# Graph attention layer followed by a top-2 mixture of eight experts

A Trainium2 kernel in raw Bass, and a series of changes to it. Each change is traced through the code, then its result is given.

The kernel normalises 2048 rows of 256 values, runs a masked graph attention over 16 row tiles, adds the result to `x`, and then sends every row through two of eight experts. In the attention part the vector engine masks `adj` tiles and forms `z`, the scalar and Pool engines apply the leaky ReLU and the exponential, and the tensor engine transposes the probabilities and multiplies them as rounded high and low parts. In the expert part Pool gathers rows from `xn2_dram` by indirect DMA into two `x_rows` slots, the tensor engine runs two layers for each of 23 tiles of 256 slots, and Pool adds the weighted results into `out`. The five engines run separate programs, and counting semaphores such as `z_ready`, `turned`, `pt_lo_ready` and `rows_in` order the reuse of SBUF buffers and PSUM banks. The eight PSUM banks carry one set of names in the attention part and another in the expert part.

## The inputs

The reference program's inputs, by name, type and shape:

~~~text
x: float32 [2048, 256]
adj: float32 [2048, 2048]
L0_gnn_W: float32 [512, 256]
L0_gnn_a_w: float32 [256]
L0_gnn_a_b: float32 []
L0_gnn_fc_w: float32 [256, 256]
L0_gnn_fc_b: float32 [256]
L0_ffn_Wg: float32 [256, 8]
L0_ffn_bg: float32 [8]
L0_ffn_W1: float32 [8, 256, 1024]
L0_ffn_b1: float32 [8, 1024]
L0_ffn_W2: float32 [8, 1024, 256]
L0_ffn_b2: float32 [8, 256]
~~~

## The kernel

This version passes the check below. Parts that the changes do not touch are left out, as marked.

~~~python
from contextlib import ExitStack
import concourse.bass as bass
from concourse import mybir
F32 = mybir.dt.float32
F32R = mybir.dt.float32r
I32 = mybir.dt.int32
ALU = mybir.AluOpType
ACT = mybir.ActivationFunctionType
AXIS = mybir.AxisListType.X
P = 128
SLOPE = 0.2
MASKED = -9000000000000000.0
LN_EPS = 1e-05
GATE_EPS = 0.01
BANK = 512
def graph_attention_experts(nc, x, adj, gnn_w, a_w, a_b, fc_w, fc_b, gate_w, gate_b, w1, b1, w2, b2, out):
    N, D = x.shape
    E, _, FF = w1.shape
    T = N // P
    DB = D // P
    FB = FF // P
    QUADS = N // BANK
    JQ = BANK // P
    TOPK = 2
    PAIRS = TOPK * N
    TILE = 2 * P
    PAIR_TILES = (PAIRS - E) // TILE + E
    SLOTS = 2 * PAIR_TILES
    TE = T * E
    NO_TOKEN = 2.0 * N
    HBANKS = FB // 2
    B2K = 32 + E
    CONSTS = 8
    assert D == 256 and N == 2048 and FB == 8 and TE == P
    ctx = ExitStack()
    with ctx:
        def sb(name, shape, dt=F32):
            return ctx.enter_context(nc.sbuf_tensor(name, shape, dt))
        def sem(name):
            return ctx.enter_context(nc.semaphore(name))
# ... lines 41 to 78 left out
        def at(name, offset, shape, dt=F32):
            return nc.alloc_sbuf_tensor_at(name, shape, dt, offset=base + offset)
        K = 1024
        w1_sb = at("w1_sb", 0, [P, E, DB, FF])
        LOW = E * DB * FF * 4
        w2_sb = at("w2_sb", LOW, [P, E, FB, D])
        A = LOW + E * FB * D * 4
        B, C, X, Z = A + 16 * K, A + 32 * K, A + 48 * K, A + 64 * K
# ... lines 87 to 111 left out
        def routing(name, shape, dt=F32):
            size = 4
            for n in shape[1:]:
                size *= n
            offset = rt[0]
            rt[0] = offset + (size + 31) // 32 * 32
            assert rt[0] <= X
            return at(name, offset, shape, dt)
# ... lines 120 to 159 left out
        x_rows = at("x_rows", Z, [P, 2, 2, D])
        bank = [ctx.enter_context(nc.psum_tensor(f"bank{i}", [P, BANK], F32)) for i in range(8)]
        turn_bank, attn_bank, wide_bank = bank[0:4], bank[4:6], bank[6:8]
        h_bank, y_bank, xt_bank = bank[0:4], bank[4:6], bank[6:8]
        xn2_dram = nc.dram_tensor("xn2_dram", [N, D], F32).ap()
        x_in = sem("x_in"); small_in = sem("small_in"); late_in = sem("late_in")
        adj_in = [sem("adj_in0"), sem("adj_in1")]
        w1_in = sem("w1_in"); w2_in = sem("w2_in"); xn2_out = sem("xn2_out"); out_init = sem("out_init")
        rows_in = [sem("rows_in0"), sem("rows_in1")]; added = sem("added")
        consts = sem("consts"); pool_step = sem("pool_step")
        proj_step = sem("proj_step"); c_ready = sem("c_ready")
        ln_var = sem("ln_var"); ln_std = sem("ln_std"); ln_step = sem("ln_step"); ln_done = sem("ln_done"); xn_ready = sem("xn_ready")
        xt_turned = sem("xt_turned"); xt_even = sem("xt_even"); xt_odd = sem("xt_odd")
        s2_psum = sem("s2_psum"); s2_ready = sem("s2_ready")
        v_psum = sem("v_psum"); v_added = sem("v_added"); v_hi_ready = sem("v_hi_ready"); v_ready = sem("v_ready")
        b1_turned = sem("b1_turned"); b1_ready = sem("b1_ready")
        s1_ready = sem("s1_ready"); s1_raw = sem("s1_raw")
        mask_ready = sem("mask_ready"); z_ready = sem("z_ready"); relu_ready = sem("relu_ready")
        e_max_ready = sem("e_max_ready"); e_ready = sem("e_ready"); probs_ready = sem("probs_ready")
        turned = sem("turned"); pt_hi_ready = sem("pt_hi_ready"); pt_lo_ready = sem("pt_lo_ready")
        attn_psum = sem("attn_psum"); rcp_ready = sem("rcp_ready"); x1_ready = sem("x1_ready")
        logits_psum = sem("logits_psum"); route = sem("route"); exp_ready = sem("exp_ready")
        logits_shifted = sem("logits_shifted"); weights_ready = sem("weights_ready")
        chosen_ready = sem("chosen_ready"); totals_psum = sem("totals_psum"); totals_ready = sem("totals_ready")
        position_psum = sem("position_psum"); onehots = sem("onehots"); slots_psum = sem("slots_psum")
        neg_max_ready = sem("neg_max_ready"); b2_zero = sem("b2_zero"); b2_hi = sem("b2_hi"); b2_lo = sem("b2_lo")
        b2_selected = sem("b2_selected"); routed_b1 = sem("routed_b1")
        tables = sem("tables"); experts_known = sem("experts_known"); xn2_ready = sem("xn2_ready")
        pool_passed = sem("pool_passed")
        gather_cols = sem("gather_cols"); add_cols = sem("add_cols")
        xt_psum = sem("xt_psum"); x_hi_ready = sem("x_hi_ready"); x_lo_ready = sem("x_lo_ready")
        w1_hi_ready = sem("w1_hi_ready"); w1_lo_ready = sem("w1_lo_ready")
        w2_hi_ready = sem("w2_hi_ready"); w2_lo_ready = sem("w2_lo_ready")
        h_psum = sem("h_psum"); h_full_ready = sem("h_full_ready")
        h_hi_ready = sem("h_hi_ready"); h_lo_ready = sem("h_lo_ready"); h_used = sem("h_used")
        y_ready = sem("y_ready")
        adj_tiles = adj.rearrange("(t p) j -> p t j", p=P)
# ... lines 197 to 201 left out
        XG = 4
        SMALL = 5
        LATE = 5
        def per_expert(ap, n=T):
            return ap.unsqueeze(2).to_broadcast([P, n, E])
        block = ctx.enter_context(nc.Block())
        @block.sync
        def _(sp):
            for g in range(XG):
                ts = slice(g * T // XG, (g + 1) * T // XG)
                sp.dma_start(x_sb[:, ts, :], x_tiles[:, ts, :]).then_inc(x_in, 16)
            sp.dma_start(gnn_ws[:, :, :], gnn_w.rearrange("(b p) f -> p b f", p=P)).then_inc(small_in, 16)
            sp.dma_start(aw_rows[:, :], a_w.unsqueeze(0).to_broadcast([P, D])).then_inc(small_in, 16)
            sp.dma_start(fcb_rows[:, :], fc_b.unsqueeze(0).to_broadcast([P, D])).then_inc(small_in, 16)
            sp.dma_start(fc_ext[:, :, 0:D], fc_w.rearrange("(b p) f -> p b f", p=P)).then_inc(small_in, 16)
            sp.dma_start(ab_col[:, :], a_b.unsqueeze(0).to_broadcast([P, 1])).then_inc(small_in, 16)
            for t in range(2):
                sp.dma_start(adj_sb[:, t, :], adj_tiles[:, t, :]).then_inc(adj_in[t], 16)
            sp.dma_start(b1_raw[:, :], b1.rearrange("e (b p) -> (e b) p", p=P)).then_inc(late_in, 16)
            sp.wait_ge(b2_zero, 1)
            sp.dma_start(b2_rows[0:E, :], b2).then_inc(late_in, 16)
            sp.dma_start(b2_rows[32:B2K, :], b2).then_inc(late_in, 16)
            sp.dma_start(gate_ws[:, :, :], gate_w.rearrange("(b p) e -> p b e", p=P)).then_inc(late_in, 16)
            sp.dma_start(gate_bs[:, :], gate_b.unsqueeze(0).to_broadcast([P, E])).then_inc(late_in, 16)
            def load_w1(t, e, half):
                sp.dma_start(w1_sb[:, e, half, :], w1_view[:, e, half, :]).then_inc(w1_in, 16)
            with sp.Fori(0, T // 2 - 1) as k:
                for par in range(2):
                    sp.wait_ge(z_ready, 2 * k + par + 1)
                    sp.dma_start(adj_sb[:, par, :], adj_tiles[:, bass.ds(2 * k + par + 2, 1), :])\
                        .then_inc(adj_in[par], 16)
                    sp.dma_start(w1_sb[:, bass.ds(k, 1), par, :], w1_view[:, bass.ds(k, 1), par, :])\
                        .then_inc(w1_in, 16)
            for half in range(DB):
                sp.dma_start(w1_sb[:, E - 1, half, :], w1_view[:, E - 1, half, :]).then_inc(w1_in, 16)
            for g in range(XG):
                ts = slice(g * T // XG, (g + 1) * T // XG)
                sp.wait_ge(x1_ready, (g + 1) * T // XG)
                sp.dma_start(out_tiles[:, ts, :], x_sb[:, ts, :]).then_inc(out_init, 16)
            sp.wait_ge(attn_psum, T)
            sp.wait_ge(e_ready, T)
            sp.wait_ge(z_ready, T)
            for e in range(E):
                sp.dma_start(w2_sb[:, e, :, :], w2_view[:, e, :, :]).then_inc(w2_in, 16)
            for g in range(XG):
                ts = slice(g * T // XG, (g + 1) * T // XG)
                sp.wait_ge(xn2_ready, (g + 1) * T // XG)
                sp.dma_start(xn2_tiles[:, ts, :], xn2[:, ts, :]).then_inc(xn2_out, 16)
            sp.wait_ge(out_init, 16 * XG)
            sp.wait_ge(added, 32 * PAIR_TILES)
        @block.gpsimd
        def _(pool):
            steps = [0]
            def after(instruction):
                instruction.then_inc(pool_step, 1)
                steps[0] += 1
                pool.wait_ge(pool_step, steps[0])
            pool.memset(ident[:, :], 0.0).then_inc(pool_step, 1)
            pool.memset(ones[:, :], 1.0).then_inc(pool_step, 1)
# ... lines 261 to 266 left out
            pool.iota(column[:, :], [[1, P]], base=0, channel_multiplier=0,
                      allow_small_or_imprecise_dtypes=True).then_inc(consts, 1)
            pool.iota(token[:, :], [[P, T]], base=1, channel_multiplier=1,
                      allow_small_or_imprecise_dtypes=True).then_inc(consts, 1)
            pool.iota(expert_id[:, :], [[1, E]], base=0, channel_multiplier=0,
                      allow_small_or_imprecise_dtypes=True).then_inc(consts, 1)
            pool.iota(tile_limits[:, :], [[TILE, E]], base=0, channel_multiplier=0,
                      allow_small_or_imprecise_dtypes=True).then_inc(consts, 1)
            pool.iota(row_expert[:, :], [[0, 1]], base=0, channel_multiplier=1,
                      allow_small_or_imprecise_dtypes=True).then_inc(consts, 1)
            pool.memset(minus_one[:, :], -1.0).then_inc(consts, 1)
            pool.memset(b2_rows[:, :], 0.0).then_inc(b2_zero, 1)
            pool.wait_ge(consts, CONSTS)
            def leaky(t, par):
                pool.wait_ge(relu_ready, 2 * t + 1)
                pool.tensor_tensor(e_max[:, par:par + 1], z_max[:, par:par + 1],
                                   relu_max[:, par:par + 1], ALU.add).then_inc(e_max_ready, 1)
                pool.wait_ge(e_max_ready, t + 1)
                pool.tensor_tensor(neg_max[:, par:par + 1], e_max[:, par:par + 1], minus_one[:, :], ALU.mult)\
                    .then_inc(neg_max_ready, 1)
                pool.wait_ge(relu_ready, 2 * t + 2)
                pool.tensor_tensor(z[:, par, :], z[:, par, :], relu_part[:, :], ALU.add).then_inc(e_ready, 1)
            with pool.Fori(0, T // 2) as k:
                for par in range(2):
                    leaky(2 * k + par, par)
            pool.wait_ge(tables, 3)
            pool.wait_ge(slots_psum, 1)
            def gather(t, par):
                pool.tensor_copy(gather_now[:, par, :], gather_idx[:, bass.ds(2 * t, 2)]).then_inc(gather_cols, 1)
                pool.wait_ge(xn2_out, 16 * XG)
                pool.wait_ge(gather_cols, t + 1)
                pool.sem_inc(pool_passed, 1)
                for h in range(2):
                    pool.indirect_dma_start(
                        out=x_rows[:, par, h, :], out_offset=None, in_=xn2_dram,
                        in_offset=bass.IndirectOffsetOnAxis(ap=gather_now[:, par, h:h + 1], axis=0))\
                        .then_inc(rows_in[par], 16)
            def add(t, par):
                pool.tensor_copy(add_now[:, par, :], add_idx[:, bass.ds(2 * t, 2)]).then_inc(add_cols, 1)
                pool.wait_ge(add_cols, t + 1)
                pool.wait_ge(y_ready, 2 * t + 2)
                for h in range(2):
                    pool.wait_ge(out_init, 16 * XG)
                    if not (isinstance(t, int) and t == 0 and h == 0):
                        pool.wait_ge(added, 32 * t + 16 * h)
                        pool.sem_inc(pool_passed, 1)
                    pool.indirect_dma_start(
                        out=out, out_offset=bass.IndirectOffsetOnAxis(ap=add_now[:, par, h:h + 1], axis=0),
                        in_=y_sb[:, par, h, :], in_offset=None, bounds_check=N - 1, oob_is_err=False,
                        compute_op=ALU.add).then_inc(added, 16)
            def step(t, par):
                if not isinstance(t, int) or t + 3 < PAIR_TILES:
                    if not isinstance(t, int) or t + 3 >= 2:
                        pool.wait_ge(xt_psum, t + 2)
                    gather(t + 3, 1 - par)
                if not isinstance(t, int) or t >= 1:
                    add(t - 1, 1 - par)
# ... lines 324 to 333 left out
        def evict_turned(eng, stage, unit, copy, done, dst):
            g, b = unit // DB, unit % DB
            eng.wait_ge(xt_turned, stage * DB * QUADS + unit + 1)
            copy(dst[:, b, g * BANK:(g + 1) * BANK], turn_bank[unit % 4][:, :]).then_inc(done, 1)
        @block.scalar
        def _(act):
            def copy(dst, src):
                return act.activation(dst, src, ACT.Copy)
            def square_root(stage):
                act.wait_ge(ln_var, stage + 1)
                act.activation(spread[:, :], newton[:, :], ACT.Sqrt).then_inc(ln_std, 1)
            def relu(t, par):
                if not isinstance(t, int) or t > 0:
                    act.wait_ge(e_ready, t)
                act.wait_ge(z_ready, t + 1)
                act.activation(relu_max[:, par:par + 1], z_max[:, par:par + 1], ACT.Relu,
                               scale=(1 - SLOPE) / SLOPE, bias=s1_pos[:, bass.ds(t, 1)]).then_inc(relu_ready, 1)
                act.activation(relu_part[:, :], z[:, par, :], ACT.Relu, scale=(1 - SLOPE) / SLOPE,
                               bias=s1_pos[:, bass.ds(t, 1)]).then_inc(relu_ready, 1)
            def exponent(t, par):
                act.wait_ge(e_ready, t + 1)
                act.wait_ge(neg_max_ready, t + 1)
                if not isinstance(t, int) or t > 1:
                    act.wait_ge(turned, 4 * t - 4)
                act.activation(probs[:, par, :], z[:, par, :], ACT.Exp, bias=neg_max[:, par:par + 1],
                               accum_out=row_sum[:, bass.ds(t, 1)]).then_inc(probs_ready, 1)
            def round_turned(t, q):
                act.wait_ge(turned, 4 * t + q + 1)
                copy(pt_hi[:, q, :], turn_bank[q][:, :]).then_inc(pt_hi_ready, 1)
            def attention(t, par):
                last = isinstance(t, int)
                if not last or t + 1 < T:
                    exponent(t + 1, 1 - par)
                round_turned(t, 0)
                round_turned(t, 1)
                if not last or t + 2 < T:
                    relu(t + 2, par)
                round_turned(t, 2)
                round_turned(t, 3)
# ... lines 373 to 400 left out
            act.wait_ge(b1_turned, 1)
            copy(b1_cols[:, :], wide_bank[1][:, 0:E * FB]).then_inc(b1_ready, 1)
            act.wait_ge(tables, 3)
            act.wait_ge(experts_known, 1)
            act.wait_ge(w1_in, 16 * DB * E)
            act.wait_ge(b1_ready, 1)
            def expert_of(t):
                return act.value_load(tile_expert[0:1, bass.ds(t, 1)], min_val=0, max_val=E - 1)
            def round_w1(t, c, e):
                cols = slice(c * FF // 2, (c + 1) * FF // 2)
                if not isinstance(t, int) or t > 0:
                    act.wait_ge(h_psum, 4 * t + 2 * c - 2)
                copy(w1_hi[:, :, cols].unsqueeze(1), w1_sb[:, bass.ds(e, 1), :, cols]).then_inc(w1_hi_ready, 1)
            def round_w2(t, c, e):
                rows = slice(c * FB // 2, (c + 1) * FB // 2)
                if not isinstance(t, int) or t > 0:
                    act.wait_ge(h_used, 4 * t + 2 * c - 2)
                copy(w2_hi[:, rows, :].unsqueeze(1), w2_sb[:, bass.ds(e, 1), rows, :]).then_inc(w2_hi_ready, 1)
            def round_x(t, par):
                act.wait_ge(xt_psum, t + 1)
                if not isinstance(t, int) or t > 1:
                    act.wait_ge(h_psum, 4 * t - 4)
                copy(xt_hi[:, par, :, :], xt_bank[par][:, :].rearrange("p (b n) -> p b n", b=DB))\
                    .then_inc(x_hi_ready, 1)
            def bias_relu(t, b, e):
                act.wait_ge(h_psum, 4 * t + b + 1)
                if not (isinstance(t, int) and t == 0 and b < 2):
                    act.wait_ge(h_lo_ready, 4 * t + b - 1)
                for i in range(2):
                    fb = 2 * b + i
                    act.activation(h_full[:, b % 2, i * TILE:(i + 1) * TILE], h_bank[b][:, i * TILE:(i + 1) * TILE],
                                   ACT.Relu, bias=b1_cols[:, bass.ds(e * FB + fb, 1)])\
                        .then_inc(h_full_ready, 1)
            def weigh(t, par):
                act.wait_ge(h_used, 4 * t + 4)
                if not isinstance(t, int) or t > 1:
                    act.wait_ge(added, 32 * t - 32)
                for h in range(2):
                    act.activation(y_sb[:, par, h, :], y_bank[h][:, 0:D], ACT.Copy,
                                   scale=slot_weight[:, bass.ds(2 * t + h, 1)]).then_inc(y_ready, 1)
            def step(t, par):
                static = isinstance(t, int)
                if not static or t >= 1:
                    weigh(t - 1, 1 - par)
                if not static or 0 <= t < PAIR_TILES:
                    if static and t == 0:
                        act.wait_ge(w2_in, 16 * E)
                    e = expert_of(t)
                    round_w2(t, 0, e)
                    round_w2(t, 1, e)
                hidden = not static or 0 <= t + 1 < PAIR_TILES
                ahead = not static or t + 2 < PAIR_TILES
                e_next = expert_of(t + 1) if hidden else None
                e_ahead = expert_of(t + 2) if ahead else None
                if hidden:
                    bias_relu(t + 1, 0, e_next)
                if ahead:
                    round_w1(t + 2, 0, e_ahead)
                if hidden:
                    bias_relu(t + 1, 1, e_next)
                if ahead:
                    round_w1(t + 2, 1, e_ahead)
                    round_x(t + 2, par)
                if hidden:
                    bias_relu(t + 1, 2, e_next)
                    bias_relu(t + 1, 3, e_next)
# ... lines 467 to 475 left out
        def _(vec):
            steps = [0]
            def after(instruction):
                instruction.then_inc(route, 1)
                steps[0] += 1
                vec.wait_ge(route, steps[0])
            def layer_norm(stage, dst):
# ... lines 483 to 490 left out
                vec.wait_ge(ln_done, (stage + 1) * T)
                vec.tensor_scalar(newton[:, :], moments[:, :, 1], LN_EPS, None, ALU.add).then_inc(ln_var, 1)
                vec.wait_ge(ln_std, stage + 1)
                after(vec.reciprocal(rstd[:, :], spread[:, :]))
                after(vec.tensor_tensor(spread[:, :], rstd[:, :], rstd[:, :], ALU.mult))
                after(vec.tensor_tensor(spread[:, :], spread[:, :], newton[:, :], ALU.mult))
                after(vec.tensor_scalar(spread[:, :], spread[:, :], -0.5, 1.5, ALU.mult, ALU.add))
                after(vec.tensor_tensor(rstd[:, :], rstd[:, :], spread[:, :], ALU.mult))
                for t in range(T):
                    vec.tensor_scalar(dst[:, t, :], x_sb[:, t, :], moments[:, t, 0:1], rstd[:, t:t + 1],
                                      ALU.subtract, ALU.mult).then_inc(xn2_ready if stage else xn_ready, 1)
            vec.wait_ge(small_in, 16 * SMALL)
            for b in range(2 * DB):
                dst = fc_ext[:, b, D:D + 1] if b < DB else c2_cols[:, b - DB:b - DB + 1]
                vec.tensor_tensor_reduce(products[:, b, :], gnn_ws[:, b, :], aw_rows[:, :], 1.0, 0.0,
                                         ALU.mult, ALU.add, dst).then_inc(proj_step, 1)
            vec.wait_ge(proj_step, 2 * DB)
            vec.wait_ge(consts, CONSTS)
            for b in range(DB):
                vec.tensor_scalar(c2_wide[:, b, :], ones[:, :], c2_cols[:, b:b + 1], None, ALU.mult)\
                    .then_inc(c_ready, 1)
            after(vec.tensor_reduce(same_expert[:, :], ident[:, :].rearrange("p (t e) -> p e t", e=E), AXIS, ALU.add))
            after(vec.tensor_tensor(earlier[:, :, :], below[:, :].rearrange("p (t e) -> p t e", e=E),
                                    same_expert[:, :].unsqueeze(1).to_broadcast([P, T, E]), ALU.mult))
            layer_norm(0, xn)
            for unit in range(1, DB * QUADS, 2):
# ... lines 517 to 528 left out
            vec.wait_ge(v_added, 2 * T)
            vec.tensor_scalar(s1_pos[:, :], s1[:, :], 1 - SLOPE, None, ALU.mult).then_inc(s1_ready, 1)
            vec.wait_ge(late_in, 16 * LATE)
            vec.tensor_copy(b2_parts[:, :], b2_rows[:, :]).then_inc(b2_hi, 1)
# ... lines 533 to 535 left out
            def mask(t, par, turn):
                vec.wait_ge(adj_in[par], 16 * turn + 16)
                vec.tensor_scalar(adj_sb[:, par, :], adj_sb[:, par, :], 0.0, MASKED, ALU.is_le, ALU.mult)\
                    .then_inc(mask_ready, 1)
            def masked(t):
                vec.wait_ge(mask_ready, t + 1)
                if not isinstance(t, int) or t > 1:
                    vec.wait_ge(probs_ready, t - 1)
            def spread_s2(t, par):
                vec.tensor_tensor_reduce(z[:, par, :], adj_sb[:, par, :], s2_rows[:, :], 1.0, -3.0e38,
                                         ALU.add, ALU.max, z_max[:, par:par + 1]).then_inc(z_ready, 1)
            def rest_turned(t, q):
                vec.wait_ge(pt_hi_ready, 4 * t + q + 1)
                vec.tensor_tensor(pt_lo[:, q, :], turn_bank[q][:, :], pt_hi[:, q, :].bitcast(F32), ALU.subtract)\
                    .then_inc(pt_lo_ready, 1)
            def finish_rows(t, par):
                vec.wait_ge(probs_ready, t + 1)
                vec.reciprocal(row_rcp[:, bass.ds(t, 1)], row_sum[:, bass.ds(t, 1)]).then_inc(rcp_ready, 1)
                vec.wait_ge(attn_psum, t + 1)
                vec.wait_ge(rcp_ready, t + 1)
                vec.scalar_tensor_tensor(x_sb[:, bass.ds(t, 1), :], attn_bank[par][:, 0:D].unsqueeze(1),
                                         row_rcp[:, bass.ds(t, 1)], x_sb[:, bass.ds(t, 1), :],
                                         ALU.mult, ALU.add).then_inc(x1_ready, 1)
            def attention(t, par, half):
                static = isinstance(t, int)
                if not static or t > 0:
                    finish_rows(t - 1, 1 - par)
                ahead = not static or t + 3 < T
                rest_turned(t, 0)
                if ahead:
                    mask(t + 3, 1 - par, half + (3 + par) // 2)
                    masked(t + 3)
                rest_turned(t, 1)
                if ahead:
                    spread_s2(t + 3, 1 - par)
                rest_turned(t, 2)
                rest_turned(t, 3)
            vec.wait_ge(s2_ready, QUADS)
            for t in range(3):
                mask(t, t % 2, t // 2)
                masked(t)
                spread_s2(t, t % 2)
            for t in range(0, 2):
                attention(t, t % 2, 0)
            with vec.Fori(1, T // 2 - 2) as k:
                for par in range(2):
                    attention(2 * k + par, par, k)
            for t in range(T - 4, T):
                attention(t, t % 2, t // 2)
            finish_rows(T - 1, 1)
            vec.wait_ge(x1_ready, T)
            layer_norm(1, xn2)
            for unit in range(1, DB * QUADS, 2):
                evict_turned(vec, 1, unit, vec.tensor_copy, xt_odd, xn2_t)
            def grid(ap, axis):
                return ap.unsqueeze(axis).to_broadcast([P, T, E])
# ... lines 592 to 599 left out
            after(vec.reciprocal(norm[:, :], norm[:, :]))
            after(vec.tensor_tensor(gates[:, :, :], gates2[:, :, :], grid(norm[:, :], 2), ALU.mult))
            def choose(k, src, hot):
                after(vec.tensor_reduce(top[:, k, :], src, AXIS, ALU.max))
                after(vec.tensor_tensor(cand[:, :, :], src, grid(top[:, k, :], 2), ALU.is_equal))
                after(vec.scalar_tensor_tensor(cand[:, :, :], cand[:, :, :], -float(E), grid(expert_id[:, :], 1),
                                               ALU.mult, ALU.add))
                after(vec.tensor_reduce(top_id[:, k, :], cand[:, :, :], AXIS, ALU.min))
                after(vec.tensor_scalar(top_id[:, k, :], top_id[:, k, :], float(E), None, ALU.add))
                after(vec.tensor_tensor(hot, grid(expert_id[:, :], 1), grid(top_id[:, k, :], 2), ALU.is_equal))
            choose(0, gates[:, :, :], first[:, :, :])
            after(vec.scalar_tensor_tensor(gates2[:, :, :], first[:, :, :], -2.0, gates[:, :, :], ALU.mult, ALU.add))
            choose(1, gates2[:, :, :], second[:, :, :])
            vec.tensor_tensor(chosen[:, :, :], first[:, :, :], second[:, :, :], ALU.add).then_inc(chosen_ready, 1)
            after(vec.tensor_tensor(norm[:, :], top[:, 0, :], top[:, 1, :], ALU.add))
            after(vec.tensor_scalar(norm[:, :], norm[:, :], GATE_EPS, None, ALU.add))
            after(vec.reciprocal(norm[:, :], norm[:, :]))
            after(vec.tensor_tensor(top_w[:, :, :], top[:, :, :],
                                    norm[:, :].unsqueeze(1).to_broadcast([P, TOPK, T]), ALU.mult))
            vec.wait_ge(position_psum, 1)
            after(vec.tensor_copy(tiles_end[:, :], attn_bank[1][:, TE:TE + E]))
            after(vec.tensor_tensor(cmp[:, :, :], tiles_end[:, :].unsqueeze(2).to_broadcast([P, E, E]),
                                    tile_limits[:, :].unsqueeze(1).to_broadcast([P, E, E]), ALU.is_gt))
            after(vec.tensor_reduce(tiles_of[:, :], cmp[:, :, :], AXIS, ALU.add))
            after(vec.tensor_tensor_scan(tiles_end[:, :], ones[:, 0:E], tiles_of[:, :], 0.0, ALU.mult, ALU.add))
            after(vec.tensor_tensor(base_pos[:, :], tiles_end[:, :], tiles_of[:, :], ALU.subtract))
            after(vec.tensor_scalar(base_pos[:, :], base_pos[:, :], float(TILE), None, ALU.mult))
            after(vec.tensor_tensor(position[:, :, :], attn_bank[1][:, 0:TE].rearrange("p (t e) -> p t e", e=E),
                                    grid(base_pos[:, :], 1), ALU.add))
            for k, hot in ((0, first), (1, second)):
                after(vec.tensor_tensor(picked[:, :, :], position[:, :, :], hot[:, :, :], ALU.mult))
                after(vec.tensor_reduce(pos[:, k, :], picked[:, :, :], AXIS, ALU.add))
            after(vec.tensor_copy(pos_int[:, :, :], pos[:, :, :]))
            after(vec.tensor_scalar(part_int[:, 0, :, :], pos_int[:, :, :], P - 1, None, ALU.bitwise_and))
            after(vec.tensor_scalar(part_int[:, 1, :, :], pos_int[:, :, :], P.bit_length() - 1, None,
                                    ALU.logical_shift_right))
            after(vec.tensor_copy(part[:, :, :, :], part_int[:, :, :, :]))
            kt = TOPK * T
            def pairs(ap, n):
                return ap.rearrange("p k t -> p (k t)").unsqueeze(2).to_broadcast([P, kt, n])
# ... lines 640 to 644 left out
            for k in range(TOPK):
                vec.tensor_tensor(slot_vals[:, k * T:(k + 1) * T, 0, :], in_slot[:, k * T:(k + 1) * T, :],
                                  token[:, :].unsqueeze(2).to_broadcast([P, T, SLOTS]), ALU.mult)\
                    .then_inc(onehots, 1)
            vec.tensor_tensor(slot_vals[:, :, 1, :], in_slot[:, :, :], pairs(top_w[:, :, :], SLOTS), ALU.mult)\
                .then_inc(onehots, 1)
            after(vec.tensor_tensor(ended[:, :, :],
# ... lines 652 to 654 left out
            after(vec.tensor_reduce(ended_sum[:, :], ended[:, :, :], AXIS, ALU.add))
            after(vec.tensor_scalar(row_expert[32:64, :], row_expert[32:64, :], -32.0, None, ALU.add))
            after(vec.tensor_scalar(b2_choice[:, :], ended_sum[0:B2K, :], row_expert[0:B2K, :], None, ALU.is_equal))
            vec.tensor_copy(tile_expert[:, :], ended_sum[0:1, :]).then_inc(experts_known, 1)
            vec.wait_ge(slots_psum, 1)
# ... lines 660 to 662 left out
            vec.tensor_copy(gather_idx[:, :], gather_f[:, :]).then_inc(tables, 1)
            after(vec.tensor_scalar(slot_empty[:, :], slot_token[:, :], 0.0, NO_TOKEN, ALU.is_equal, ALU.mult))
            vec.scalar_tensor_tensor(add_idx[:, :], slot_token[:, :], -1.0, slot_empty[:, :], ALU.add, ALU.add)\
                .then_inc(tables, 1)
            vec.wait_ge(experts_known, 1)
            def expert_of(t):
                return vec.value_load(tile_expert[0:1, bass.ds(t, 1)], min_val=0, max_val=E - 1)
            def rest_w1(t, c, e):
                cols = slice(c * FF // 2, (c + 1) * FF // 2)
                vec.wait_ge(w1_hi_ready, 2 * t + c + 1)
                vec.tensor_tensor(w1_lo[:, :, cols].unsqueeze(1), w1_sb[:, bass.ds(e, 1), :, cols],
                                  w1_hi[:, :, cols].bitcast(F32).unsqueeze(1), ALU.subtract).then_inc(w1_lo_ready, 1)
            def rest_w2(t, c, e):
                rows = slice(c * FB // 2, (c + 1) * FB // 2)
                vec.wait_ge(w2_hi_ready, 2 * t + c + 1)
                vec.tensor_tensor(w2_lo[:, rows, :].unsqueeze(1), w2_sb[:, bass.ds(e, 1), rows, :],
                                  w2_hi[:, rows, :].bitcast(F32).unsqueeze(1), ALU.subtract).then_inc(w2_lo_ready, 1)
            def rest_x(t, par):
                vec.wait_ge(x_hi_ready, t + 1)
                vec.tensor_tensor(xt_lo[:, par, :, :], xt_bank[par][:, :].rearrange("p (b n) -> p b n", b=DB),
                                  xt_hi[:, par, :, :].bitcast(F32), ALU.subtract).then_inc(x_lo_ready, 1)
            def split_hidden(t, b):
                hi = h_hi[:, 2 * b:2 * b + 2, :]
                full = h_full[:, b % 2, :].rearrange("p (i n) -> p i n", i=2)
                vec.wait_ge(h_full_ready, 8 * t + 2 * b + 2)
                if not isinstance(t, int) or t > 0:
                    vec.wait_ge(h_used, 4 * t + b - 3)
                vec.tensor_copy(hi, full).then_inc(h_hi_ready, 1)
                vec.wait_ge(h_hi_ready, 4 * t + b + 1)
                vec.tensor_tensor(h_lo[:, 2 * b:2 * b + 2, :], full, hi.bitcast(F32), ALU.subtract)\
                    .then_inc(h_lo_ready, 1)
            def select_bias(t):
                if not isinstance(t, int) or t > 0:
                    vec.wait_ge(h_used, 4 * t)
                vec.tensor_scalar(b2_select[:, :], ones[0:B2K, :], b2_choice[:, bass.ds(t, 1)], None, ALU.mult)\
                    .then_inc(b2_selected, 1)
            def step(t, par):
                static = isinstance(t, int)
                if not static or 0 <= t < PAIR_TILES:
                    select_bias(t)
                    e = expert_of(t)
                    rest_w2(t, 0, e)
                    rest_w2(t, 1, e)
                hidden = not static or 0 <= t + 1 < PAIR_TILES
                ahead = not static or t + 2 < PAIR_TILES
                e_ahead = expert_of(t + 2) if ahead else None
                if ahead:
                    rest_w1(t + 2, 0, e_ahead)
                if hidden:
                    split_hidden(t + 1, 0)
                if ahead:
                    rest_w1(t + 2, 1, e_ahead)
                    rest_x(t + 2, par)
                if hidden:
                    split_hidden(t + 1, 1)
                    split_hidden(t + 1, 2)
                    split_hidden(t + 1, 3)
# ... lines 720 to 727 left out
        def _(pe):
            def turn_rows(stage, src):
                for unit in range(DB * QUADS):
                    g, b = unit // DB, unit % DB
                    pe.wait_ge(xn2_ready if stage else xn_ready, 4 * g + 4)
                    if unit >= 4:
                        pe.wait_ge(xt_odd if b else xt_even, stage * QUADS + unit // 2 - 1)
                    for j in range(JQ):
                        mm = pe.transpose(turn_bank[unit % 4][:, j * P:(j + 1) * P],
                                          src[:, JQ * g + j, b * P:(b + 1) * P], ident[:, :])
                    mm.then_inc(xt_turned, 1)
            pe.wait_ge(consts, CONSTS)
            turn_rows(0, xn)
            pe.wait_ge(xt_even, QUADS)
            pe.wait_ge(xt_odd, QUADS)
            pe.wait_ge(c_ready, DB)
            for c in range(QUADS):
                if c >= 2:
                    pe.wait_ge(s2_ready, c - 1)
                for b in range(DB):
                    mm = pe.matmul(wide_bank[c % 2][:, :], c2_wide[:, b, :], xn_t[:, b, c * BANK:(c + 1) * BANK],
                                   start=(b == 0), stop=(b == DB - 1))
                mm.then_inc(s2_psum, 1)
            for t in range(T):
                if t >= 2:
                    pe.wait_ge(v_added, 2 * t - 2)
                for b in range(DB):
                    mm = pe.matmul(attn_bank[t % 2][:, 0:D + 1], xn_t[:, b, t * P:(t + 1) * P], fc_ext[:, b, :],
                                   start=(b == 0), stop=(b == DB - 1))
                mm.then_inc(v_psum, 1)
            def turn(t, par, q):
                if q == 0:
                    pe.wait_ge(probs_ready, t + 1)
                if not isinstance(t, int) or t > 0:
                    pe.wait_ge(pt_lo_ready, 4 * t + q - 3)
                for j in range(JQ):
                    c = (JQ * q + j) * P
                    mm = pe.transpose(turn_bank[q][:, j * P:(j + 1) * P], probs[:, par, c:c + P], ident[:, :])
                mm.then_inc(turned, 1)
            def attend(t, par, q):
                if q == 0 and (not isinstance(t, int) or t > 1):
                    pe.wait_ge(x1_ready, t - 1)
                pe.wait_ge(pt_lo_ready, 4 * t + q + 1)
                for j in range(JQ):
                    block_j = JQ * q + j
                    cols = slice(j * P, (j + 1) * P)
                    passes = ((pt_hi, v_hi), (pt_hi, v_lo), (pt_lo, v_hi))
                    for n, (left, right) in enumerate(passes):
                        mm = pe.matmul(attn_bank[par][:, 0:D], left[:, q, cols], right[:, block_j, :],
                                       start=(block_j == 0 and n == 0), stop=(block_j == T - 1 and n == 2))
                if q == QUADS - 1:
                    mm.then_inc(attn_psum, 1)
            def attention(t, par):
                for q in range(QUADS):
                    attend(t, par, q)
                    if not isinstance(t, int) or t + 1 < T:
                        turn(t + 1, 1 - par, q)
# ... lines 785 to 819 left out
            def turn_x(t, par, half):
                pe.wait_ge(rows_in[par], 32 * half + 32)
                if not isinstance(t, int) or t > 1:
                    pe.wait_ge(x_lo_ready, t - 1)
                for b in range(DB):
                    for h in range(2):
                        mm = pe.transpose(xt_bank[par][:, b * TILE + h * P:b * TILE + (h + 1) * P],
                                          x_rows[:, par, h, b * P:(b + 1) * P], ident[:, :])
                mm.then_inc(xt_psum, 1)
# ... lines 829 to 843 left out
            def second_layer(t):
                if not isinstance(t, int) or t > 0:
                    pe.wait_ge(y_ready, 2 * t)
                pe.wait_ge(b2_selected, t + 1)
                for h in range(2):
                    pe.matmul(y_bank[h][:, 0:D], b2_select[:, :], b2_parts[:, :], start=True, stop=False)
                for b in range(HBANKS):
                    pe.wait_ge(h_lo_ready, 4 * t + b + 1)
                    if b % 2 == 0:
                        pe.wait_ge(w2_lo_ready, 2 * t + b // 2 + 1)
                    for fb in (2 * b, 2 * b + 1):
                        for h in range(2):
                            rows = slice(h * P, (h + 1) * P)
                            for left, right in ((h_hi, w2_hi), (h_hi, w2_lo), (h_lo, w2_hi)):
                                mm = pe.matmul(y_bank[h][:, 0:D], left[:, fb, rows], right[:, fb, :], start=False,
                                               stop=(fb == FB - 1 and left is h_lo))
                    mm.then_inc(h_used, 1)
            def step(t, par, half):
                static = isinstance(t, int)
                if not static or t + 2 < PAIR_TILES:
                    turn_x(t + 2, par, half + 1)
                if not static or 0 <= t + 1 < PAIR_TILES:
                    first_layer(t + 1, 1 - par)
                if not static or t >= 0:
                    second_layer(t)
            pe.wait_ge(b2_lo, 1)
            pe.wait_ge(b1_ready, 1)
            for t in range(-2, 2):
                step(t, t % 2, t // 2)
            with pe.Fori(1, PAIR_TILES // 2 - 1) as k:
                for par in range(2):
                    step(2 * k + par, par, k)
            for t in range(2 * (PAIR_TILES // 2 - 1), PAIR_TILES):
                step(t, t % 2, t // 2)
_INS = ["x", "adj", "L0_gnn_W", "L0_gnn_a_w", "L0_gnn_a_b", "L0_gnn_fc_w", "L0_gnn_fc_b", "L0_ffn_Wg",
        "L0_ffn_bg", "L0_ffn_W1", "L0_ffn_b1", "L0_ffn_W2", "L0_ffn_b2"]
def kernel(**inputs):
    import numpy as np
    import concourse.bacc as bacc
    from concourse.bass_utils import run_bass_kernel_spmd
    nc = bacc.Bacc("TRN2", target_bir_lowering=False, num_devices=1)
    arrays, args = {}, []
    for name in _INS:
        a = np.ascontiguousarray(inputs[name]).reshape(np.shape(inputs[name]) or (1,))
        arrays[name] = a
        args.append(nc.dram_tensor(name, a.shape, mybir.dt.from_np(a.dtype), kind="ExternalInput").ap())
    shape = arrays["x"].shape
    args.append(nc.dram_tensor("out", shape, F32, kind="ExternalOutput").ap())
# ... lines 892 to 894 left out
~~~

## The check

Each version is built for the chip and then run in the instruction-level simulator with its race detector on. The run must end, and the outputs must be finite and agree with the reference within bounds. A version can fail by a data race (a PSUM bank conflict among them), a semaphore race, a deadlock, NaN or inf, wrong values, a read of memory that it has not written, or a refusal by the build. The simulator fills memory that was never written with NaN and refuses most reads of bytes that still belong to an earlier tile.

## Change 1, to the kernel above

~~~diff
--- before.py
+++ after.py
@@ -295,7 +295,6 @@
                 pool.tensor_copy(gather_now[:, par, :], gather_idx[:, bass.ds(2 * t, 2)]).then_inc(gather_cols, 1)
                 pool.wait_ge(xn2_out, 16 * XG)
                 pool.wait_ge(gather_cols, t + 1)
-                pool.sem_inc(pool_passed, 1)
                 for h in range(2):
                     pool.indirect_dma_start(
                         out=x_rows[:, par, h, :], out_offset=None, in_=xn2_dram,
~~~

The change removes the `pool_passed` increment that `gather` makes between its waits and its two indirect DMAs. Two things are to be checked: whether every wait on `pool_passed` can still be met by the increments that remain, and whether both indirect DMAs in `gather` are still held until the waits on `xn2_out` and `gather_cols` have passed.

`pool_passed` is declared once and stands in `pool.sem_inc(pool_passed, 1)` in `gather` and in `add`, and no printed line waits on it. The line in `gather` runs before the two DMAs are issued, so it announces no landed row. The waits behind a gather take other counts. Each DMA adds 16 to `rows_in[par]`, and `turn_x` holds `pe.wait_ge(rows_in[par], 32 * half + 32)`. A slot of `x_rows` is reused behind `pool.wait_ge(xt_psum, t + 2)`, raised by the transposes of tile `t + 1`, which has the parity of tile `t + 3`. A lower `pool_passed` holds none of these back.

Between the copy into `gather_now` and the loop over `h` stand `pool.wait_ge(xn2_out, 16 * XG)` and `pool.wait_ge(gather_cols, t + 1)`. Four stores add 16 each, which makes 64, and each copy adds 1. The Trainium skill's page "DMA: Bandwidth & Descriptors" states that a semaphore wait happens on the issuing sequencer before dispatch. Both DMAs follow both waits in Pool's program, so each finds its indices written and `xn2_dram` stored.

Verdict: it passes the check.

Result: the version passed the check.

## Change 2, to the kernel above

~~~diff
--- before.py
+++ after.py
@@ -756,8 +756,8 @@
                                    start=(b == 0), stop=(b == DB - 1))
                 mm.then_inc(v_psum, 1)
             def turn(t, par, q):
-                if q == 0:
-                    pe.wait_ge(probs_ready, t + 1)
+                if q % 2 == 0:
+                    pe.wait_ge(probs_ready, 2 * t + q // 2 + 1)
                 if not isinstance(t, int) or t > 0:
                     pe.wait_ge(pt_lo_ready, 4 * t + q - 3)
                 for j in range(JQ):
~~~

The change makes `turn` wait on `probs_ready` at `q` 0 and 2 instead of at `q` 0 alone, with a target of `2 * t + q // 2 + 1`. Two things are to be checked: whether `exponent` increments `probs_ready` often enough to reach each target, and whether those increments can arrive without themselves depending on the transposes that `turn` holds back.

`exponent` increments `probs_ready` once for each row tile, so `exponent(t)` brings it to `t + 1`, and 16 tiles bring it to 16. The new targets are `2 * t + 1` at `q` 0 and `2 * t + 2` at `q` 2, which reach 32 for tile 15. The total is too small, and the order of the engines stops the kernel long before that.

The scalar engine's `attention(t, par)` runs `exponent(t + 1, 1 - par)` first and its four `round_turned` calls after it. `turn` for tile 0 needs counts 1 and 2, which `exponent` gives for tiles 0 and 1. For tile 1, quarter 0 needs 3, given by `exponent` of tile 2 at the head of `attention(1)`. Quarters 0 and 1 then raise `turned` to 6.

Quarter 2 of tile 1 waits for 4, which `exponent` of tile 3 gives at the head of `attention(2)`. The scalar engine is still in `attention(1)`, where `round_turned(t, 2)` waits for `turned` 7. Only quarter 2 makes it 7, so each engine waits for the other.

Verdict: it deadlocks.

Result: the version deadlocked.

~~~text
DeadlockException: Deadlock detected!
simulate(): machine quiescent with 8 timeline(s) still parked — deadlock:
  Core 0: ACT waits for PE, PE waits for ACT.
  The program has branches, so an instruction said to be still to come may never run.
  Core 0: ACT is stuck at I-598 (Activation, kernel.py:341): turned (Sem140) is 6 and must be >= 7. PE I-3182 (Matmult, kernel.py:765) would add 1, but comes 4 instructions after I-3178, where PE is stuck; 25 more instructions would add to it.
  Core 0: PE is stuck at I-3178 (EventSemaphore, just before kernel.py:765): probs_ready (Sem139) is 3 and must be >= 4. ACT I-621 (Activation, kernel.py:358) would add 1, but comes 8 instructions after I-598, where ACT is stuck; 4 more instructions would add to it.
[cut]
~~~

## Change 3, on top of change 1

~~~diff
--- before.py
+++ after.py
@@ -282,7 +282,7 @@
                 pool.tensor_tensor(e_max[:, par:par + 1], z_max[:, par:par + 1],
                                    relu_max[:, par:par + 1], ALU.add).then_inc(e_max_ready, 1)
                 pool.wait_ge(e_max_ready, t + 1)
-                pool.tensor_tensor(neg_max[:, par:par + 1], e_max[:, par:par + 1], minus_one[:, :], ALU.mult)\
+                pool.tensor_scalar(neg_max[:, par:par + 1], e_max[:, par:par + 1], -1.0, None, ALU.mult)\
                     .then_inc(neg_max_ready, 1)
                 pool.wait_ge(relu_ready, 2 * t + 2)
                 pool.tensor_tensor(z[:, par, :], z[:, par, :], relu_part[:, :], ALU.add).then_inc(e_ready, 1)
@@ -293,8 +293,8 @@
             pool.wait_ge(slots_psum, 1)
             def gather(t, par):
                 pool.tensor_copy(gather_now[:, par, :], gather_idx[:, bass.ds(2 * t, 2)]).then_inc(gather_cols, 1)
+                pool.wait_ge(gather_cols, t + 1)
                 pool.wait_ge(xn2_out, 16 * XG)
-                pool.wait_ge(gather_cols, t + 1)
                 for h in range(2):
                     pool.indirect_dma_start(
                         out=x_rows[:, par, h, :], out_offset=None, in_=xn2_dram,
~~~

The change computes `neg_max` with a `tensor_scalar` by -1.0 instead of a `tensor_tensor` with `minus_one`, and swaps the two waits in `gather`. Two things are to be checked: whether `neg_max` receives the same value and stays ordered after the write of `e_max`, and whether both indirect DMAs still start only after the `gather_cols` and `xn2_out` waits.

`leaky` writes `e_max` with the `tensor_tensor` that increments `e_max_ready`, and `pool.wait_ge(e_max_ready, t + 1)` stands between it and the new `tensor_scalar`. The old second operand, `minus_one`, was filled by `pool.memset(minus_one[:, :], -1.0)`. The immediate -1.0 is the same factor, and multiplying an fp32 value by it only flips the sign. The new instruction writes the same `neg_max[:, par:par + 1]` and carries the same `.then_inc(neg_max_ready, 1)`, so `exponent` still finds `t + 1` after one increment for each tile. The memset still adds its 1 to `consts`, so `CONSTS` stays 8.

In `gather` the copy into `gather_now` adds 1 to `gather_cols`, and both waits follow it and precede the loop over `h`. `gather_cols` needs only that copy and Pool's earlier ones. `xn2_out` needs the sync engine's four stores of 16 each, and the sync engine asks Pool for `e_ready` at 16, which Pool's loop over `leaky` has raised before any gather. Neither wait depends on the other, and both counts only grow here, so passing them in either order leaves both conditions true before each indirect DMA is issued.

Verdict: it passes the check.

Result: the version passed the check.

## Change 4, to the kernel above

~~~diff
--- before.py
+++ after.py
@@ -560,14 +560,10 @@
                 static = isinstance(t, int)
                 if not static or t > 0:
                     finish_rows(t - 1, 1 - par)
-                ahead = not static or t + 3 < T
                 rest_turned(t, 0)
-                if ahead:
+                rest_turned(t, 1)
+                if not static or t + 3 < T:
                     mask(t + 3, 1 - par, half + (3 + par) // 2)
-                    masked(t + 3)
-                rest_turned(t, 1)
-                if ahead:
-                    spread_s2(t + 3, 1 - par)
                 rest_turned(t, 2)
                 rest_turned(t, 3)
             vec.wait_ge(s2_ready, QUADS)
~~~

The change removes the calls to `masked` and `spread_s2` from the vector engine's `attention` and moves `mask` after `rest_turned(t, 1)`. Two things are to be checked: whether `z_ready` reaches every count that `relu` and the sync engine wait for, and whether `z` and `z_max` are written for every row tile before they are read.

`spread_s2` raises `z_ready`. The prologue `for t in range(3):` calls it for tiles 0, 1 and 2, and `attention` called it for tiles 3 to 15. With that call gone the count stays at 3, while `relu` waits for `t + 1` and the sync engine's loop for values up to 14.

In the scalar engine's `attention(1)`, two `round_turned` calls bring `pt_hi_ready` to 6, and then `relu` for tile 3 waits for `z_ready` 4. `round_turned(t, 2)` stands behind it. In its own `attention(1)` the vector engine passes `mask` for tile 4, whose load needs `z_ready` 3, and reaches `rest_turned(t, 2)`, which waits for `pt_hi_ready` 7. The scalar engine waits for a `spread_s2` that the vector engine's `attention` no longer calls, and the vector engine waits for the scalar engine. The tensor engine's `attend` then waits for `pt_lo_ready` 7.

For tile 3, `z[:, 1, :]` and `z_max` still hold what tile 1 left. That second fault stays unseen, because `relu` is held before it reads them.

Verdict: it deadlocks.

Result: the version deadlocked.

~~~text
DeadlockException: Deadlock detected!
simulate(): machine quiescent with 47 timeline(s) still parked — deadlock:
  core 0 I-2006: parked on SemWait { wait: SyncWait { sync_type: semaphore, id: 141, ant_name: Some("pt_hi_ready"), wait_mode: sem_ge_imm, wait_value: Some(7), wait_reg: None }, receive_overhead_ns: 7 }
  core 0 I-2008: parked on DeviceAcquire { device: Engine { engine: DVE, component: WAIT_STAGE }, role: OTHER, parts: DeviceParts { mask: 65535, mode: 0 } }
  core 0 I-2010: parked on DeviceAcquire { device: Engine { engine: DVE, component: WAIT_STAGE }, role: OTHER, parts: DeviceParts { mask: 65535, mode: 0 } }
  core 0 I-259: parked on SemWait { wait: SyncWait { sync_type: semaphore, id: 136, ant_name: Some("relu_ready"), wait_mode: sem_ge_reg, wait_value: None, wait_reg: Some("Pool_tmp_256") }, receive_overhead_ns: 35 }
[cut]
~~~

## Change 5, to the kernel above

~~~diff
--- before.py
+++ after.py
@@ -867,7 +867,6 @@
                 if not static or t >= 0:
                     second_layer(t)
             pe.wait_ge(b2_lo, 1)
-            pe.wait_ge(b1_ready, 1)
             for t in range(-2, 2):
                 step(t, t % 2, t // 2)
             with pe.Fori(1, PAIR_TILES // 2 - 1) as k:
~~~

The change removes the tensor engine's wait on `b1_ready` ahead of its expert steps. Two things are to be checked: whether the scalar engine's copy from `wide_bank[1]` into `b1_cols` is ordered before `turn_x` writes `xt_bank[1]`, and whether the waits that remain in `turn_x` and `first_layer` order each reused PSUM bank after its last reader.

`wide_bank` and `xt_bank` are both `bank[6:8]`, so `wide_bank[1]` and `xt_bank[1]` are one bank. The scalar engine reads it in `copy(b1_cols[:, :], wide_bank[1][:, 0:E * FB])`, which increments `b1_ready`. On the tensor engine step -2 calls `turn_x` for tile 0, and step -1 calls it for tile 1, writing `xt_bank[1]`. Ahead of that write stand `pe.wait_ge(b2_lo, 1)` and `rows_in` at 32 for each parity. `rows_in` counts landed gather rows. Pool starts the gathers on `tables` 3, and the one wait on `b1_ready` still printed is the scalar engine's own, behind its own wait for `tables` 3, so a landed row does not show that the copy has finished.

In `turn_x` the wait `pe.wait_ge(x_lo_ready, t - 1)` applies only for `t > 1`, where it covers `rest_x` and, through `x_hi_ready`, `round_x`. Tile 1 skips it. `first_layer` for tile 0 stands after `turn_x` in step -1, so a wait inside it comes too late. The Trainium skill's page "PSUM — Partial Sum Buffer" makes a TensorE write beside a ScalarE read of one bank and quadrant a collision. This pair is unordered, a data race.

Verdict: it fails with a data race.

Result: the version failed with a data race.

~~~text
PsumBankConflict: PSUM bank conflict (core 0): PE WRITE(bank7) and the earlier Activation READ(bank7) both use PSUM bank 7, partitions 0-31, and nothing orders them: the earlier instruction is Activation instruction #145 and engine PE is only synchronized with Activation instructions through #144. Two engines may not access one 2048-byte PSUM bank within the same 32-partition quadrant at the same time, reads included and whether or not their bytes overlap (here partitions 0-127 on Activation and 0-127 on PE): the bank is one single-ported RAM per partition and the hardware does not arbitrate. On trn2 the NEFF runs to completion and NRT reports TRAINIUM_NC_ERROR_TYPE_PSUM_COLLISION (NRT_EXEC_COMPLETED_WITH_ERR, code 1004), a colliding read can return corrupted data and a colliding Activation or DVE write is mostly dropped; measured for every pairing of a PE write, an Activation read or write and a DVE read or write in one block, clean across quadrants and across banks. Order the two with a semaphore wait, or put them on different banks. (neuron-cc's scheduler fences such pairs, in a pass concourse does not run; Tile serializes the accesses to each PSUM bank.)
[cut]
~~~

## Change 6, to the kernel above

~~~diff
--- before.py
+++ after.py
@@ -558,18 +558,24 @@
                                          ALU.mult, ALU.add).then_inc(x1_ready, 1)
             def attention(t, par, half):
                 static = isinstance(t, int)
+                here = not static or t >= 0
+                following = not static or t + 1 < T
+                ahead = not static or 3 <= t + 3 < T
+                if here:
+                    rest_turned(t, 2)
                 if not static or t > 0:
                     finish_rows(t - 1, 1 - par)
-                ahead = not static or t + 3 < T
-                rest_turned(t, 0)
                 if ahead:
                     mask(t + 3, 1 - par, half + (3 + par) // 2)
                     masked(t + 3)
-                rest_turned(t, 1)
+                if here:
+                    rest_turned(t, 3)
+                if following:
+                    rest_turned(t + 1, 0)
                 if ahead:
                     spread_s2(t + 3, 1 - par)
-                rest_turned(t, 2)
-                rest_turned(t, 3)
+                if following:
+                    rest_turned(t + 1, 1)
             vec.wait_ge(s2_ready, QUADS)
             for t in range(3):
                 mask(t, t % 2, t // 2)
~~~

The change reorders the vector engine's `attention` so that step `t` runs `rest_turned` for quarters 2 and 3 of `t` and quarters 0 and 1 of `t + 1`. Two things are to be checked: whether every quarter of every `t` from 0 is covered so that `pt_lo_ready` matches its waits, and whether the new order leaves no circular wait among the engines.

The vector engine's first calls are `for t in range(0, 2):`, so the sequence opens with step 0. That step runs `rest_turned` for quarters 2 and 3 of tile 0 and quarters 0 and 1 of tile 1. Quarters 0 and 1 of tile 0 fall in no step. The first call writes `pt_lo[:, 2, :]` and raises `pt_lo_ready` to 1.

On the tensor engine `attend` for tile 0, quarter 0, waits for exactly 1, and its third pass `(pt_lo, v_hi)` then reads `pt_lo[:, 0, cols]`. The first write of that quarter is `rest_turned(t + 1, 0)`, which needs `pt_hi_ready` 5 and so `turned` 5. `turn` for tile 1 gives that, after `attend(t, par, q)` in the same loop, and the Trainium skill's page "TensorE: Matmul & The Clock Gate" has MATMULs start and complete in program order. The read therefore precedes every write of that quarter of `pt_lo`.

The counts also fall short. Steps 0 to 14 give 60 increments and step 15 gives 2, so 62 stand against the 64 that the last `attend` needs. That second fault lies at tile 15, and the unwritten read is met at tile 0.

Verdict: it reads memory that it has not written, or goes out of bounds.

Result: the version read memory that it had not written, or went out of bounds.

~~~text
RuntimeError: Attempt to read data for sbuf tensor pt_lo_59 (id: 53) accessed memory that's potentially conflicting with
  - xn_t_72 (line 80, 
~~~
